# A change to a kernel

A Trainium2 kernel in raw Bass. Each change is traced through the code before it is run; then its result is given, and at the end why.

## The inputs

From the reference program:

~~~python
kernel_name = 'mk_metaformer_d2_conv_nhwc256_r2_1051cb'
~~~

The reference program's inputs, by name, type and shape:

~~~text
x: float32 [4, 112, 112, 128]
L0_conv_w_qkv: float32 [128, 384]
L0_conv_q_bias: float32 [128]
L0_conv_v_bias: float32 [128]
L0_conv_scale: float32 [8, 1, 1]
L0_conv_cpb_w1: float32 [2, 256]
L0_conv_cpb_b1: float32 [256]
L0_conv_cpb_w2: float32 [256, 8]
L0_conv_w_proj: float32 [128, 128]
L0_conv_b_proj: float32 [128]
L0_ffn_attention_mask: float32 [8, 1, 1, 2048]
L0_ffn_wr: float32 [128, 1]
L0_ffn_br: float32 [1]
L0_ffn_w1: float32 [128, 512]
L0_ffn_b1: float32 [512]
L0_ffn_w2: float32 [512, 128]
L0_ffn_b2: float32 [128]
L1_conv_w: float32 [3, 3, 128, 128]
L1_ffn_W_gat: float32 [128, 16]
L1_ffn_att_src: float32 [4, 4]
L1_ffn_att_dst: float32 [4, 4]
L1_ffn_b_gat: float32 [16]
L1_ffn_ln_gamma: float32 [16]
L1_ffn_ln_beta: float32 [16]
L1_ffn_W1: float32 [4, 128, 256]
L1_ffn_b1: float32 [4, 256]
L1_ffn_W2: float32 [4, 256, 128]
L1_ffn_b2: float32 [4, 128]
L1_ffn_edge_index: int32 [2, 524288]
~~~

## The kernel

This version passes the check below. Parts that the changes do not touch are left out, as marked.

~~~python
from contextlib import ExitStack
import numpy as np
import concourse.bass as bass
from concourse import mybir
F32 = mybir.dt.float32
BF16 = mybir.dt.bfloat16
I32 = mybir.dt.int32
ALU = mybir.AluOpType
ACT = mybir.ActivationFunctionType
AX_X = mybir.AxisListType.X
P = 128
B, H, W, C = 4, 112, 112, 128
M = B * H * W
# ... lines 14 to 31 left out
WIN, SHIFT, HEADS, HD = 8, 4, 8, 16
PAIRS = M // P
PPS = 7
STRIPS = PAIRS // PPS
SPI = H // WIN
GRP = 4
VW = 2 * HD + 2
QK_EPS = 1.55e-05
TINY = 1e-30
class Bias:
    T, HID = (2 * WIN - 1) ** 2, 256
    def __init__(self, nc, ctx, d, tables):
        def sb(name, shape, dt=F32):
            return ctx.enter_context(nc.sbuf_tensor("mb_" + name, shape, dt))
# ... lines 46 to 50 left out
        self.bias, self.masks = sb("bias", [P, HEADS, WIN * WIN]), sb("masks", [P, 4, WIN * WIN])
        self.full = sb("full", [P, 4, HEADS, WIN * WIN])
        self.sem = {n: ctx.enter_context(nc.semaphore("mb_" + n)) for n in
                    ("loaded", "masks_in", "hidden", "relu", "table", "exp", "sig", "bt_out", "spread", "bias_in", "sum", "full_out")}
    def sync(self, sp):
        d, sem, T, bt_dram, bias_dram = self.d, self.sem, self.T, self.tables["bt"], self.tables["bias"]
# ... lines 57 to 63 left out
        with sp.Fori(0, WIN) as qr:
            with sp.Fori(0, WIN) as qc:
                at = (7 - qr) * 15 + (7 - qc)
                src = bass.AP(bt_dram.tensor, at, [[T, HEADS], [15, WIN], [1, WIN]])
                dst = bass.AP(bias_dram.tensor, (qr * WIN + qc) * 512, [[64, HEADS], [8, WIN], [1, WIN]])
                sp.dma_start(dst, src).then_inc(sem["spread"], 16)
        sp.wait_ge(sem["spread"], 16 * WIN * WIN)
        for w in range(2):
            sp.dma_start(self.bias[64 * w:64 * w + 64, :, :].rearrange("p h k -> p (h k)"), bias_dram).then_inc(sem["bias_in"], 16)
# ... lines 73 to 76 left out
    def tensor(self, pe, banks):
# ... lines 78 to 82 left out
        for m in range(2):
            last = nc.tensor.matmul(banks[2][0:HEADS, 0:T], self.w2[:, m, :], self.hid[:, m, :], start=m == 0, stop=m == 1)
        last.then_inc(sem["table"], 1)
    def scalar(self, act, banks):
        nc, sem, T = self.nc, self.sem, self.T
        for m in range(2):
            act.wait_ge(sem["hidden"], m + 1)
            nc.scalar.activation(self.hid[:, m, :], banks[m][:, 0:T], ACT.Relu, bias=self.b1[:, m:m + 1]).then_inc(sem["relu"], 1)
        act.wait_ge(sem["table"], 1)
        nc.scalar.activation(self.bt[:, 0, :], banks[2][0:HEADS, 0:T], ACT.Exp, scale=-1.0).then_inc(sem["exp"], 1)
    def sigmoid(self, v):
# ... lines 94 to 97 left out
        nc.vector.reciprocal(bt[:, 0, :], bt[:, 1, :]).then_inc(sem["sig"], 1)
        v.wait_ge(sem["sig"], 2)
        nc.vector.tensor_scalar(bt[:, 2, :], bt[:, 0, :], 16.0, None, ALU.mult).then_inc(sem["sig"], 1)
    def add_masks(self, v):
# ... lines 102 to 104 left out
        for m in range(4):
            mk = self.masks[:, m, :].rearrange("p (o k) -> p o k", o=1).to_broadcast([P, HEADS, WIN * WIN])
            nc.vector.tensor_tensor(self.full[:, m, :, :], self.bias[:, :, :], mk, ALU.add).then_inc(sem["sum"], 1)
def sort_edges(nc, edges, sgn_dram, ident_dram, src_dram, dst_dram, same_dram, first_dram, bias):
    with ExitStack() as ctx:
        def sb(name, shape, dt):
            return ctx.enter_context(nc.sbuf_tensor(name, shape, dt))
        def sem(name):
            return ctx.enter_context(nc.semaphore(name))
# ... lines 114 to 119 left out
        ident = sb("so_ident", [P, P], F32)
# ... lines 121 to 127 left out
        NCH, LOCAL = 8, 12
# ... lines 129 to 144 left out
        with nc.Block() as block:
# ... lines 146 to 156 left out
            def _(sp):
# ... lines 158 to 160 left out
                sp.dma_start(ident[:, :], ident_dram).then_inc(loaded, 16)
                bias.sync(sp)
# ... lines 163 to 168 left out
            def _(act):
                bias.scalar(act, banks)
                act.wait_ge(loaded, 64)
                for item, (s, m, t, f) in zip(plan, at):
                    if item[0] == "flip":
                        _, a, b, k = item
                        act.wait_ge(stepped.sem, s)
                        for c in range(NCH):
                            w = slice(512 * c, 512 * c + 512)
                            nc.scalar.activation(b[:, w], a[:, w], ACT.Copy,
                                                 scale=sgn[:, k - LOCAL:k - LOCAL + 1]).then_inc(scaled.sem, 1)
                    elif item[0] == "turn":
                        _, a, b = item
                        for c in range(0, NCH, 2):
                            act.wait_ge(turned.sem, t + c + 1)
                            nc.scalar.activation(b[:, 512 * c:512 * c + 512], banks[c][:, :], ACT.Copy).then_inc(moved.sem, 1)
            @block.tensor
            def _(pe):
                bias.tensor(pe, banks)
                pe.wait_ge(loaded, 64)
                for item, (s, m, t, f) in zip(plan, at):
# ... lines 190 to 195 left out
                    for c in range(NCH):
                        if f and t // NCH % 2 == 0:
                            pe.wait_ge(scaled.sem, f - NCH + c + 1)
                        for q in range(4):
                            w = slice(512 * c + P * q, 512 * c + P * (q + 1))
                            last = nc.tensor.transpose(banks[c][:, P * q:P * (q + 1)], a[:, w], ident[:, :])
                        last.then_inc(turned.sem, 1)
            @block.vector
            def _(v):
# ... lines 205 to 220 left out
                for n, (item, (s, m, t, f)) in enumerate(zip(plan, at)):
                    if n == 8:
                        bias.sigmoid(v)
                    if n == 50:
                        bias.add_masks(v)
                    if item[0] == "stage":
# ... lines 227 to 232 left out
                        r = slice(None, None, -1) if mirror and d > 1 else slice(None)
# ... lines 234 to 256 left out
        clear(nc, (loaded, stepped.sem, scaled.sem, turned.sem, moved.sem, stored, *bias.sem.values()))
# ... lines 258 to 266 left out
def attention(nc, d, tables, x1_dram, score_sb, stats_sb, search):
    with ExitStack() as ctx:
        def sb(name, shape, dt=F32):
            return ctx.enter_context(nc.sbuf_tensor("at_" + name, shape, dt))
        def ps(name, shape):
            return ctx.enter_context(nc.psum_tensor("at_" + name, shape, F32))
        def sem(name):
            return ctx.enter_context(nc.semaphore("at_" + name))
        ident = sb("ident", [P, P])
        wqkv = sb("wqkv", [P, 3 * C])
        wproj = sb("wproj", [P, C])
# ... lines 278 to 283 left out
        eps = sb("eps", [P, 3])
# ... lines 285 to 290 left out
        x1 = [sb(f"x1{i}", [P, PPS, C]) for i in range(2)]
# ... lines 292 to 299 left out
        wdot = [sb(f"wdot{i}", [P, PPS]) for i in range(2)]
        wtmp = [sb(f"wtmp{i}", [P, 2, PPS]) for i in range(2)]
        junk = [sb(f"junk{i}", [P, C]) for i in range(2)]
        xh = [sb(f"xh{i}", [P, C]) for i in range(2)]
        xT = [sb(f"xT{i}", [P, 2, P]) for i in range(2)]
        xT2 = [t[:, :, :].rearrange("p k c -> p (k c)") for t in xT]
        qk = [sb(f"qk{i}", [P, 2 * P]) for i in range(2)]
        sq = [sb(f"sq{i}", [P, 2 * P]) for i in range(2)]
        nl = [sb(f"nl{i}", [P, 2 * P]) for i in range(2)]
# ... lines 309 to 335 stand in the diff
            for u in range(-4, HALF):
                emit(Step(eng, u, u, 0, 0, True, False))
            with eng.Fori(1, STRIPS // 2 - 1) as i:
                for u in range(HALF):
                    emit(Step(eng, u, i * HALF + u, i * 2, i, False, False))
            for u in range(HALF + 3):
                emit(Step(eng, u, N - HALF + u, STRIPS - 2, STRIPS // 2 - 1, False, True))
        class Step:
            def __init__(self, eng, u, t, s0, i, first, last):
                self.eng, self.u, self.t, self.s0, self.i, self.first, self.last = eng, u, t, s0, i, first, last
            def has(self, off):
                return not (self.first and self.u + off < 0) and not (self.last and self.u + off >= HALF)
            def wait(self, name, off, per=1, k=None):
                if self.has(off):
                    self.eng.wait_ge(S[name], (self.t + off) * per + (per if k is None else k))
            def slot(self, off):
                return (self.u + off) % 2
# ... lines 353 to 355 left out
        with nc.Block() as block:
            @block.sync
            def _(sp):
                for dst, src in ((ident[:, :], d["ident"]), (wqkv[:, :], d["w_qkv"]), (wproj[:, :], d["w_proj"]),
# ... lines 360 to 365 left out
                def emit(p):
                    strip, s, j = p.strip(4)
                    if p.has(4) and j == PPS - 1 and not p.last and p.u + 4 < HALF:
                        p.wait("xh", 4)
                        sp.sem_inc(S["passed_sp"], 1)
# ... lines 371 to 373 left out
                    if p.has(-3) and j == PPS - 1:
                        p.wait("x1", -3)
                        sp.dma_start(x1_dram[bass.ds(strip, 1)].rearrange("o p u c -> (o p) u c"), x1[s][:, :, :]).then_inc(S[f"x_out{s}"], 16)
                pairs_of(sp, emit)
                for s in range(2):
                    sp.wait_ge(S[f"x_out{s}"], 16 * (STRIPS // 2))
            @block.tensor
            def _(pe):
                pe.wait_ge(S["consts_in"], 16 * 8)
                pe.wait_ge(S["setup"], 5)
                nc.tensor.matmul(p_proj, vb_cols[:, :], wproj[:, :], start=True, stop=False)
                nc.tensor.matmul(p_proj, ones[0:1, :], bproj[:, :], start=False, stop=True).then_inc(S["beff_p"], 1)
                pe.wait_ge(S["setup"], 6)
                def emit(p):
# ... lines 388 to 393 stand in the diff
                        p.wait("xT", 3)
                        p.wait("v", 2)
                        for j in range(2):
                            nc.tensor.matmul(p_qkv[:, j, :], wqkv[:, C * j:C * (j + 1)], xT2[r][:, 0:P], start=True, stop=True)
# ... lines 398 to 408 stand in the diff
                                rows = slice(32 * g, 32 * g + 32)
# ... lines 410 to 442 stand in the diff
                        p.wait("pT", -1)
                        for g in range(GRP):
                            mm = nc.tensor.transpose(p_pT[:, g, :], pr[p.slot(0)][:, P * g:P * (g + 1)], ident[:, :])
                        mm.then_inc(S["pTp"], 1)
                pairs_of(pe, emit)
            @block.gpsimd
            def _(pool):
                def emit(p):
                    if p.has(3):
                        r = p.slot(3)
                        p.wait("qk", 3)
                        p.wait("norm", 1)
# ... lines 455 to 462 left out
            def _(act):
                nc.scalar.preload_act_table_set("natural_log_exp_and_others")
                act.wait_ge(S["consts_in"], 16 * 8)
                nc.scalar.activation(kscale[:, 0:1], consts[:, 1:2], ACT.Exp).then_inc(S["ks"], 1)
                act.wait_ge(S["setup"], 5)
                def xrstd(s, strip):
                    act.wait_ge(S["xstat"], 2 * (strip + 1))
                    nc.scalar.activation(lnv[s][:, :], mv[s][:, :, 1], ACT.Ln, bias=eps[:, 0:1]).then_inc(S["xrstd"], 1)
                    act.wait_ge(S["xrstd"], 2 * strip + 1)
                    nc.scalar.activation(rstd[s][:, :], lnv[s][:, :], ACT.Exp, scale=-0.5).then_inc(S["xrstd"], 1)
                def wrstd(s, strip):
                    act.wait_ge(S["wstat"], strip + 1)
                    nc.scalar.activation(wln[s][:, :], wmv[s][:, :, 1], ACT.Ln, bias=eps[:, 1:2]).then_inc(S["wrstd"], 1)
                    act.wait_ge(S["wrstd"], 2 * strip + 1)
                    nc.scalar.activation(wrs[s][:, :], wln[s][:, :], ACT.Exp, scale=-0.5).then_inc(S["wrstd"], 1)
                def emit(p):
                    if p.u == 0 or p.u == -4:
# ... lines 480 to 485 stand in the diff
                        p.wait("qkvp", 3)
                        p.wait("qkn", 1)
                        p.wait("sq", 1)
                        p.wait("outp", -4)
                        nc.scalar.activation(qk[r][:, 0:P], p_qkv[:, 0, :], ACT.Identity, bias=consts[:, 0:1])
                        nc.scalar.activation(qk[r][:, P:2 * P], p_qkv[:, 1, :], ACT.Copy).then_inc(S["qk"], 1)
# ... lines 492 to 513 stand in the diff
                        twice = p_xT.rearrange("p (o c) -> p o c", o=1).to_broadcast([P, 2, P])
                        nc.scalar.activation(xT[p.slot(4)][:, :, :], twice, ACT.Copy).then_inc(S["xT"], 1)
                    if p.has(0):
                        p.wait("pTp", 0)
                        p.wait("outp", -2)
                        nc.scalar.activation(pT[p.slot(0)][:, :, :], p_pT[:, :, :], ACT.Copy).then_inc(S["pT"], 1)
                    if p.has(2):
                        r = p.slot(2)
                        p.wait("qkn", 2)
                        p.wait("scores", 0)
                        for e in range(2):
                            ins = nc.scalar.activation(kn[r][:, :, e, :], qkn[r][:, P:2 * P].rearrange("p (w k) -> p w k", w=2),
                                                       ACT.Copy, scale=kscale[:, 1 + e:2 + e])
# ... lines 527 to 531 left out
                    for off in (-4, -3) if p.last and p.u == HALF + 2 else (-4,):
                        strip, s, j = p.strip(off)
                        if j == PPS - 1 and p.has(off):
                            wrstd(s, strip)
                pairs_of(act, emit)
            @block.vector
            def _(v):
                nc.vector.memset(eps[:, 0:1], 1e-6)
                nc.vector.memset(eps[:, 1:2], 1e-5)
                nc.vector.memset(eps[:, 2:3], TINY)
# ... lines 542 to 552 stand in the diff
                v.wait_ge(S["setup"], 3)
                v.wait_ge(S["ks"], 1)
                nc.vector.tensor_scalar(nswr[:, 1:2], nswr[:, 0:1], -1.0, None, ALU.mult)
                for e in range(2):
                    nc.vector.tensor_scalar(kscale[:, 1 + e:2 + e], kscale[:, 0:1], consts[:, 2 + e:3 + e], None, ALU.mult).then_inc(S["setup"], 1)
                v.wait_ge(S["beff_p"], 1)
                nc.vector.tensor_copy(beff[:, :], p_proj).then_inc(S["setup"], 1)
                v.wait_ge(S["setup"], 6)
                def stats(s, strip):
                    v.wait_ge(S[f"x_in{s}"], (strip // 2 + 1) * 16 if isinstance(strip, int) else (strip >> 1) * 16 + 16)
# ... lines 563 to 566 left out
                    v.sem_inc(S["passed"], 1)
# ... lines 568 to 570 left out
                def residual(s):
                    be = beff[:, :].rearrange("p (o c) -> p o c", o=1).to_broadcast([P, PPS, C])
                    nc.vector.tensor_tensor(xb[s][:, :, :], xs[s][:, :, :], be, ALU.add).then_inc(S["xb"], 1)
                def score(s, strip):
                    v.wait_ge(S["wrstd"], 2 * (strip + 1))
                    nc.vector.scalar_tensor_tensor(wtmp[s][:, 0, :], wmv[s][:, :, 0], nswr[:, 1:2], wdot[s][:, :],
                                                   ALU.mult, ALU.add).then_inc(S["score"], 1)
                    v.wait_ge(S["score"], 3 * strip + 1)
                    nc.vector.tensor_tensor(wtmp[s][:, 1, :], wtmp[s][:, 0, :], wrs[s][:, :], ALU.mult).then_inc(S["score"], 1)
                    v.wait_ge(S["score"], 3 * strip + 2)
                    nc.vector.tensor_copy(stats_sb[:, bass.ds(strip * PPS, PPS), 0], wmv[s][:, :, 0])
                    nc.vector.tensor_copy(stats_sb[:, bass.ds(strip * PPS, PPS), 1], wrs[s][:, :])
                    nc.vector.tensor_scalar(score_sb[:, bass.ds(strip * PPS, PPS)], wtmp[s][:, 1, :], consts[:, 4:5], None,
                                            ALU.add).then_inc(S["score"], 1)
                def emit(p):
# ... lines 586 to 588 left out
                    if p.has(0):
# ... lines 590 to 592 left out
                        p.wait("prob", -2)
                        bias = bm[:, bass.ds(last_row(v, strip) * 2 + int(j == PPS - 1), 1), :].rearrange("p o (g k) -> p (o g) k", g=GRP)
                        nc.vector.tensor_tensor(lg[q][:, :, :].rearrange("p (g e) k -> p g (e k)", g=GRP),
                                                p_s[:, :, 0:P], bias, ALU.add).then_inc(S["logit"], 1)
                    if p.has(0):
                        p.wait("logit", 0, 3, 1)
                        nc.vector.tensor_reduce(mx[q][:, :], lg[q][:, :, :], AX_X, ALU.max).then_inc(S["logit"], 1)
                        p.wait("logit", 0, 3, 2)
                        top = mx[q][:, :].rearrange("p (h o) -> p h o", o=1).to_broadcast([P, HEADS, 64])
                        nc.vector.tensor_tensor(lm[q][:, :, :], lg[q][:, :, :], top, ALU.subtract).then_inc(S["logit"], 1)
                    if p.has(4):
                        strip, s, j = p.strip(4)
                        if j == 0 or p.u == -4:
                            v.wait_ge(S["xrstd"], 2 * (strip + 1))
# ... lines 607 to 621 stand in the diff
                        p.wait("qk", 2)
# ... lines 623 to 628 stand in the diff
                        if j == 0 and not (p.first and p.u - 3 < HALF):
                            v.wait_ge(S[f"x_out{s}"], (p.s0 >> 1) * 16)
                        nc.vector.tensor_tensor(x1[s][:, j, :], p_proj, xb[s][:, j, :], ALU.add).then_inc(S["x1"], 1)
                        p.wait("x1", -3)
                        nc.vector.tensor_tensor_reduce(out=junk[p.slot(-3)][:, :], in0=x1[s][:, j, :], in1=wr[:, :], scale=1.0, scalar=0.0,
                                                       op0=ALU.mult, op1=ALU.add, accum_out=wdot[s][:, j:j + 1])
                        nc.vector.bn_stats(wst[s][:, j, :], x1[s][:, j, :]).then_inc(S["dot"], 1)
                        if j == PPS - 1:
                            p.wait("dot", -3)
                            v.sem_inc(S["passed"], 1)
                            for j in range(PPS):
                                ins = nc.vector.bn_aggr(wmv[s][:, j, :], wst[s][:, j, :])
                            ins.then_inc(S["wstat"], 1)
                            if p.last and p.u == HALF + 2:
                                score(s, strip)
# ... lines 644 to 648 left out
                    if j == 4 and not (p.first and p.u < PPS) and p.u < HALF:
                        score(1 - s, strip - 1)
# ... lines 651 to 668 left out
def select_tokens(nc, d, score_sb, gate_sb, spans):
    with ExitStack() as ctx:
        def sb(name, shape, dt=F32):
            return ctx.enter_context(nc.sbuf_tensor("se_" + name, shape, dt))
# ... lines 673 to 763 left out
    def has(self, off):
        return not isinstance(self.t, int) or 0 <= self.t + off < self.count
    def wait(self, name, off, per=1, k=None):
        if self.has(off):
            self.eng.wait_ge(self.sems[name], (self.t + off) * per + (per if k is None else k))
# ... lines 769 to 775 left out
    def slot(self, off):
        return (self.u + off) % 2
# ... lines 778 to 785 left out
def image_rows(nc, strip, half, rows):
# ... lines 787 to 792 left out
    return nc.s_assert_within(row, 0, B * PADW - rows, skip_runtime_bounds_check_because="strip < STRIPS")
# ... lines 794 to 801 left out
def routed_ffn(nc, d, x1_dram, x2_dram, stats_sb, gate_sb, pixels):
    HID = 4 * C
    with ExitStack() as ctx:
        def sb(name, shape, dt=F32):
            return ctx.enter_context(nc.sbuf_tensor("ff_" + name, shape, dt))
        def two(name, shape, dt=F32):
            return [sb(f"{name}{i}", shape, dt) for i in range(2)]
        def ps(name, shape, dt=F32):
            return ctx.enter_context(nc.psum_tensor("ff_" + name, shape, dt))
        ident = sb("ident", [P, P])
# ... lines 812 to 817 left out
        x1, t1, t12, x2 = (two(n, [P, PPS, C]) for n in ("x1", "t1", "t12", "x2"))
# ... lines 819 to 828 left out
        p_t = [ps(f"p_t{i}", [P, 512]) for i in range(2)]
        p_h = [ps(f"p_h{i}", [P, 512]) for i in range(2)]
        p_y = [ps(f"p_y{i}", [P, 4, P]) for i in range(2)]
        p_q = ps("p_q", [P, 1024], BF16)
        p_o0 = ps("p_o0", [P, 512])
        p_o = [p_o0[:, :], p_h[0][:, 0:3 * P]]
        S = {n: ctx.enter_context(nc.semaphore("ff_" + n)) for n in (
            "consts_in", "ready", "x_in0", "x_in1", "x_out0", "x_out1", "t1", "t12", "trp", "tT", "hp", "hT", "op", "yT", "yp",
            "x2", "stat", "ve", "rstd", "xq", "xi", "qp", "pix", "passed")}
        groups = ((0, 4), (4, 7))
        with nc.Block() as block:
            @block.sync
            def _(sp):
                for dst, src in ((ident[:, :], d["ident"]), (w1[:, :], d["f_w1"]), (w2[:, :, :], d["f_w2"]),
                                 (b1[:, :], d["f_b1"]), (b2[:, :], d["f_b2"].rearrange("o c -> c o"))):
                    sp.dma_start(dst, src).then_inc(S["consts_in"], 16)
                def emit(p):
                    if p.has(2):
                        p.wait("t1", 0)
                        p.wait("t12", 0)
                        sp.dma_start(x1[p.slot(2)][:, :, :], x1_dram[bass.ds(p.t + 2, 1)].rearrange("o p u c -> (o p) u c")).then_inc(S[f"x_in{p.slot(2)}"], 16)
# ... lines 850 to 861 left out
            def _(pe):
                pe.wait_ge(S["consts_in"], 16 * 5)
                pe.wait_ge(S["ready"], 1)
                def emit(p):
                    if p.has(0):
# ... lines 867 to 879 left out
                        for g, (a, b) in enumerate(groups):
                            p.wait("hT", 0, 8, 4 * g + 4)
                            p.wait("yT", -1, 2, g + 1)
                            for m in range(4):
                                mm = nc.tensor.matmul(p_o[g], w2[:, m, :], hT[g][:, m, :], start=m == 0, stop=m == 3)
                            mm.then_inc(S["op"], 1)
                    if p.has(1):
                        for g, (a, b) in enumerate(groups):
                            p.wait("t1", 1)
                            p.wait("tT", 0, 2, g + 1)
                            for j in range(a, b):
                                mm = nc.tensor.transpose(p_t[g][:, P * (j - a):P * (j - a + 1)], t1[p.slot(1)][:, j, :], ident[:, :])
                            mm.then_inc(S["trp"], 1)
                    if p.has(-1):
                        p.wait("xi", -1)
                        p.wait("pix", -2)
                        for j in range(PPS):
                            mm = nc.tensor.transpose(p_q[:, P * j:P * (j + 1)], xi[p.slot(-1)][:, j, :], identb[:, :])
                        mm.then_inc(S["qp"], 1)
                    if p.has(0):
                        for g, (a, b) in enumerate(groups):
                            p.wait("yT", 0, 2, g + 1)
                            p.wait("x2", -1, 2, g + 1)
                            for j in range(a, b):
                                mm = nc.tensor.transpose(p_y[g][:, j - a, :], yT[g][:, P * (j - a):P * (j - a + 1)], ident[:, :])
                            mm.then_inc(S["yp"], 1)
                trips(pe, S, STRIPS, 2, 1, 1, emit)
            @block.gpsimd
            def _(pool):
                def emit(p):
                    if p.has(1):
# ... lines 911 to 913 left out
                        nc.gpsimd.tensor_tensor(t12[s][:, :, :], x1[s][:, :, :], t1[s][:, :, :], ALU.add).then_inc(S["t12"], 1)
# ... lines 915 to 920 left out
            def _(act):
                act.wait_ge(S["consts_in"], 16 * 5)
                def emit(p):
                    if p.has(0):
                        s = p.slot(0)
                        for n in range(8):
# ... lines 927 to 930 left out
                            nc.scalar.activation(hT[h][:, m, :], p_h[n % 2][:, 0:512 - P * h], ACT.Gelu_apprx_tanh, bias=b1[:, m:m + 1]).then_inc(S["hT"], 1)
                        for g in range(2):
                            p.wait("op", 0, 2, g + 1)
                            p.wait("yp", -1, 2, g + 1)
                            nc.scalar.activation(yT[g][:, :], p_o[g], ACT.Identity, bias=b2[:, 0:1]).then_inc(S["yT"], 1)
# ... lines 936 to 940 left out
                    if p.has(-1):
                        p.wait("qp", -1)
                        q = p_q[:, 0:PPS * P].rearrange("p (k r c) -> p r k c", k=14, r=WIN)
                        for hf in range(2):
                            rows = pixels[:, bass.ds(image_rows(nc, p.t - 1, hf, 6) + 1, SHIFT), :]
# ... lines 946 to 1000 left out
                        v.sem_inc(S["passed"], 1)
# ... lines 1002 to 1010 left out
HROWS = ROWS // 2
# ... lines 1012 to 1014 left out
def convolve(nc, d, pixels, x2_dram, x3_dram, tT_dram, rec_dram, recs_dram, start_dram, adst_dram):
    with ExitStack() as ctx:
        def sb(name, shape, dt=F32):
            return ctx.enter_context(nc.sbuf_tensor("co_" + name, shape, dt))
        def two(name, shape, dt=F32):
            return [sb(f"{name}{i}", shape, dt) for i in range(2)]
        def ps(name, shape, dt=F32):
            return ctx.enter_context(nc.psum_tensor("co_" + name, shape, dt))
        ident = sb("ident", [P, P])
# ... lines 1024 to 1030 left out
        eps = sb("eps", [P, 1])
# ... lines 1032 to 1052 left out
        S = {**own, **dict(zip(("sc0", "sc1"), d["soft"][13:15]))}
        with nc.Block() as block:
# ... lines 1055 to 1084 left out
            def _(pe):
                pe.wait_ge(S["consts_in"], 16 * 5)
                pe.wait_ge(S["first"], 1)
                for b in range(B):
                    mm = nc.tensor.transpose(p_f[:, b, :], first_f[:, b, :], ident[0:H, 0:H])
                mm.then_inc(S["firstp"], 1)
                pe.wait_ge(S["wq"], 7)
                def turn(p, h):
                    p.wait("xc", 0, 2, h + 1)
                    p.wait("x3", -1, 2, h + 1)
                    for r in range(HROWS):
                        mm = nc.tensor.transpose(p_x[h][:, r, :], xc[h][:, r, :], ident[:, :])
                    mm.then_inc(S["px"], 1)
                def emit(p):
                    if p.has(0):
                        s = p.slot(0)
                        p.wait("win", 0)
                        for h in range(2):
                            p.wait("xc", -1, 2, h + 1)
                            for k in range(TAPS):
                                dy, dx = k // 3, k % 3
                                mm = nc.tensor.matmul(p_c[h][:, :, :], wq[:, k, :], win[s][:, h, dy:dy + HROWS, dx:dx + W],
# ... lines 1107 to 1109 left out
                    if p.has(-1):
                        s = p.slot(-1)
                        p.wait("t", -1)
                        for h in range(2):
                            p.wait("tT", -2, 2, h + 1)
                            for r in range(HROWS):
                                mm = nc.tensor.transpose(p_t[h][:, r, :], t[s][:, HROWS * h + r, :], ident[0:W, 0:W])
# ... lines 1117 to 1119 left out
                    if p.has(-1):
# ... lines 1121 to 1123 left out
                        for r in range(ROWS):
                            mm = nc.tensor.matmul(p_r[:, r, :], tT[s][:, r, :], wcat[:, :], start=True, stop=True)
# ... lines 1126 to 1135 left out
                        pool.sem_inc(S["passed"], 1)
                        p.wait("rec", -1)
                        pool.sem_inc(S["passed"], 1)
# ... lines 1139 to 1147 left out
            def _(act):
                act.wait_ge(S["consts_in"], 16 * 5)
                nc.scalar.activation(wt[:, :, :], w[:, :, :], ACT.Tanh).then_inc(S["tanh"], 1)
                def emit(p):
                    if p.has(1):
                        s = p.slot(1)
                        p.wait("conv", -1, 2)
                        for h in range(2):
                            rows = bass.ds(image_rows(nc, p.t + 1, h, HROWS + 2), HROWS + 2)
# ... lines 1157 to 1183 left out
            def _(v):
# ... lines 1185 to 1212 left out
                def emit(p):
                    if p.has(0):
# ... lines 1215 to 1217 left out
                        for h in range(2):
                            rr = slice(HROWS * h, HROWS * h + HROWS)
# ... lines 1220 to 1226 left out
                        v.sem_inc(S["passed"], 1)
# ... lines 1228 to 1249 left out
class Search:
    def __init__(self, nc, ctx, d, dst_dram, first_dram):
        def sb(name, shape, dt=F32):
            return ctx.enter_context(nc.sbuf_tensor("es_" + name, shape, dt))
# ... lines 1254 to 1265 left out
        self.S = {**self.own, **dict(zip(("first0", "first1", "block0", "block1"), d["soft"][0:4]))}
    def load(self):
        nc, d = self.nc, self.d
        with ExitStack() as ctx:
            ident, diag, ones = (ctx.enter_context(nc.sbuf_tensor("es_" + n, [P, P], F32)) for n in ("ident", "diag", "ones"))
# ... lines 1271 to 1290 left out
    def wait(self, eng, name, at, per, k=None, back=0):
        item = at[0] * 2 + at[1] - back
        if not isinstance(item, int) or item >= 0:
            eng.wait_ge(self.S[name], item * per + (per if k is None else k))
# ... lines 1295 to 1302 left out
        pool.sem_inc(self.S["passed"], 1)
# ... lines 1304 to 1310 left out
        pool.sem_inc(self.S["passed"], 1)
# ... lines 1312 to 1320 left out
        s, S, vec = at[1] % 2, self.S, self.nc.vector
# ... lines 1322 to 1332 left out
        s, S, vec = at[1] % 2, self.S, self.nc.vector
# ... lines 1334 to 1345 left out
        s, S, vec = at[1] % 2, self.S, self.nc.vector
# ... lines 1347 to 1354 left out
class Spans:
    def __init__(self, nc, ctx, rp_sb, rp_dram, rps_dram, start_dram, end_dram, adst_dram, carry_dram):
        def sb(name, shape, dt=F32):
            return ctx.enter_context(nc.sbuf_tensor("sp_" + name, shape, dt))
# ... lines 1359 to 1365 left out
        self.saved, self.copied, self.loaded, step, self.stored = self.sems = [
            ctx.enter_context(nc.semaphore("sp_" + n)) for n in ("saved", "copied", "loaded", "step", "stored")]
# ... lines 1368 to 1412 left out
EXPERTS = 4
# ... lines 1414 to 1427 left out
        self.use = 0 if self.early else i + 1 if k < EARLY else i
        self.second = not self.early and isinstance(i, int) and i == 0
    def wait(self, eng, sem, per, k, back=0):
        if isinstance(self.seq, int):
            if (self.seq - back) * per + k > 0:
                eng.wait_ge(sem, (self.seq - back) * per + k)
        else:
            eng.wait_ge(sem, (self.seq - back) * per + k)
# ... lines 1436 to 1444 left out
def graph_and_experts(nc, d, src_dram, dst_dram, same_dram, first_dram, rec_dram, adst_dram, tT_dram, scan_dram, carry_dram, y_dram):
    with ExitStack() as ctx:
        def sb(name, shape, dt=F32):
            return ctx.enter_context(nc.sbuf_tensor("gr_" + name, shape, dt))
        def two(name, shape, dt=F32):
            return [sb(f"{name}{i}", shape, dt) for i in range(2)]
        def ps(name, shape, dt=F32):
            return ctx.enter_context(nc.psum_tensor("gr_" + name, shape, dt))
        ident = sb("ident", [P, P])
# ... lines 1454 to 1473 left out
        heads, tails, prior, after = (sb(n, [P, CH]) for n in ("heads", "tails", "before", "after"))
# ... lines 1475 to 1490 left out
        S = {**own, **dict(zip(("ga0", "ga1", "gb0", "gb1", "head_in", "carried"), d["soft"][5:11]))}
        with nc.Block() as block:
            @block.sync
            def _(sp):
# ... lines 1495 to 1504 left out
                def store_experts(b):
                    b.wait(sp, S["z"], 1, 1)
                    for q in range(4):
                        rows = bass.AP(y_dram.tensor, b.tokens * (EXPERTS * C) + 32 * q,
# ... lines 1509 to 1544 left out
                        pool.sem_inc(S["passed"], 1)
# ... lines 1546 to 1558 left out
            def _(pe):
                pe.wait_ge(S["consts_in"], 16 * 9)
                def experts(b):
# ... lines 1562 to 1565 left out
                    for x in range(EXPERTS):
                        b.wait(pe, S["yb"], EXPERTS, x + 1, 1)
                        b.wait(pe, S["hT"], 8, 2 * x + 2)
                        for k in range(2):
                            mm = nc.tensor.matmul(p_y[x][:, :], w2[:, 2 * x + k, :], hT[:, 2 * x + k, :], start=k == 0, stop=k == 1)
# ... lines 1571 to 1579 left out
                for k in range(3):
                    mm = nc.tensor.transpose(p_e[:, k, :], ends[:, k, :], ident[:, :])
                mm.then_inc(S["endp"], 1)
                pe.wait_ge(S["end"], 12)
                for k, tile in enumerate((cm, cs)):
                    mm = nc.tensor.transpose(p_c[:, k, :], tile[:, 0:P], ident[0:20, 0:20])
# ... lines 1586 to 1736 left out
def combine(nc, d, end_dram, scan_dram, carry_dram, recs_dram, x3_dram, y_dram, out_dram):
    with ExitStack() as ctx:
        def sb(name, shape, dt=F32):
            return ctx.enter_context(nc.sbuf_tensor("cb_" + name, shape, dt))
# ... lines 1741 to 1746 left out
        eps = sb("eps", [P, 1])
# ... lines 1748 to 1760 left out
        S = {n: ctx.enter_context(nc.semaphore("cb_" + n)) for n in (
            "consts_in", "set", "in0", "in1", "xy0", "xy1", "pre", "f", "sq", "act", "sum", "prod", "out0", "out1", "passed", "passed_sp")}
# ... lines 1763 to 1777 left out
                        sp.sem_inc(S["passed_sp"], 1)
# ... lines 1779 to 1782 left out
                        sp.sem_inc(S["passed_sp"], 1)
# ... lines 1784 to 1793 left out
                    sp.sem_inc(S["passed_sp"], 1)
# ... lines 1795 to 1809 left out
                        pool.sem_inc(S["passed"], 1)
# ... lines 1811 to 1813 left out
                        pool.sem_inc(S["passed"], 1)
# ... lines 1815 to 1958 left out
def shape_tables():
# ... lines 1960 to 1965 left out
    for row in range(2):
        for col in range(2):
            for w in range(2):
                rr = region if row else np.zeros(WIN, int)
# ... lines 1970 to 1987 left out
def metaformer(nc, d, out_dram):
# ... lines 1989 to 1995 left out
    x1, x2, x3 = dram("x1", (STRIPS, P, PPS, C)), dram("x2", (STRIPS, W, WIN, C)), dram("x3", (M, C))
# ... lines 1997 to 2000 left out
    with ExitStack() as ctx:
        score = ctx.enter_context(nc.sbuf_tensor("score", [P, PAIRS], F32))
# ... lines 2003 to 2009 left out
        pixels = ctx.enter_context(nc.sbuf_tensor("pixels", [P, B * PADW, PADW], BF16))
# ... lines 2011 to 2066 left out
~~~

## The check

Each version is built for the chip and then run in the instruction-level simulator with its race detector on. The run must end, and the outputs must be finite and agree with the reference within bounds. A version can fail by a data race, a semaphore race, a deadlock, NaN or inf, wrong values, a read of memory that it has not written, or a refusal by the build. The simulator fills memory that was never written with NaN and refuses most reads of bytes that still belong to an earlier tile.

## Change 1, to the kernel above

~~~diff
--- before.py
+++ after.py
@@ -309,27 +309,27 @@
         rs = [sb(f"rs{i}", [P, 2 * P]) for i in range(2)]
         qkn = [sb(f"qkn{i}", [P, 2 * P]) for i in range(2)]
         kn = [sb(f"kn{i}", [P, 2, 2, 64]) for i in range(2)]
-        vbd = [sb(f"vbd{i}", [P, 2, GRP, VW]) for i in range(PPS)]
+        vbd = [sb(f"vbd{i}", [P, 2, GRP, 2 * HD]) for i in range(PPS)]
         lg = [sb(f"lg{i}", [P, HEADS, 64]) for i in range(2)]
         lm = [sb(f"lm{i}", [P, HEADS, 64]) for i in range(2)]
         mx = [sb(f"mx{i}", [P, HEADS]) for i in range(2)]
         pr = [sb(f"pr{i}", [P, HEADS * 64]) for i in range(2)]
         pT = [sb(f"pT{i}", [P, GRP, P]) for i in range(2)]
-        rc = [sb(f"rc{i}", [P, HEADS]) for i in range(2)]
-        on = [sb(f"on{i}", [P, C]) for i in range(2)]
-        oT = [sb(f"oT{i}", [P, P]) for i in range(2)]
+        ld = [sb(f"ld{i}", [P, P]) for i in range(2)]
+        rc = [sb(f"rc{i}", [P, P]) for i in range(2)]
+        oT = [sb(f"oT{i}", [P, P]) for i in range(PPS)]
+        heads2 = sb("heads2", [P, 2, HD])
         p_s = ps("p_s", [P, GRP, 512])
         p_proj = p_s[:, 1, P:P + C]
-        p_O = p_s[:, 0, P:P + GRP * VW].rearrange("p (g v) -> p g v", g=GRP)
         p_n = ps("p_n", [P, 512])
+        p_den, p_xT = p_n[:, 256:384], p_n[:, 384:512]
         p_qkv = ps("p_qkv", [P, 4, P])
-        p_tr = ps("p_tr", [P, 512])
-        p_xT, p_oT = p_tr[:, 0:P], p_tr[:, 192:320]
+        p_O = ps("p_O", [P, P])
         p_pT = ps("p_pT", [P, GRP, P])
         S = {n: sem(n) for n in (
             "consts_in", "setup", "ks", "beff_p", "x_in0", "x_in1", "x_out0", "x_out1", "xstat", "xrstd", "xb",
             "xh", "xTp", "xT", "qkvp", "qk", "v", "sq", "norm", "rs", "qkn", "kn", "scores",
-            "logit", "prob", "pTp", "pT", "outp", "on", "oTp", "oT", "proj", "x1", "dot", "wstat", "wrstd", "score", "passed", "passed_sp")}
+            "logit", "prob", "pTp", "pT", "outp", "den", "oT", "proj", "x1", "dot", "wstat", "wrstd", "score", "passed", "passed_sp")}
         N = PAIRS
         HALF = 2 * PPS
         def pairs_of(eng, emit):
@@ -388,6 +388,8 @@
                     if p.has(2):
                         p.wait("sq", 2)
                         p.wait("rs", 1, 2, 1)
+                        p.wait("den", -2, 2, 1)
+                        p.wait("xT", 3)
                         nc.tensor.matmul(p_n[:, 0:256], same_head[:, :], sq[p.slot(2)][:, :], start=True, stop=True).then_inc(S["norm"], 1)
                     if p.has(3):
                         r = p.slot(3)
@@ -398,11 +400,24 @@
                         for j in range(2):
                             mm = nc.tensor.matmul(p_qkv[:, 2 + j, :], xT2[r][:, 64 * j:64 * j + P], wqkv[:, 2 * C:3 * C], start=True, stop=True)
                         mm.then_inc(S["qkvp"], 1)
+                    if p.has(-1):
+                        r = p.slot(-1)
+                        vb = vbd[(p.u - 1) % PPS]
+                        p.wait("pT", -1)
+                        p.wait("v", -1)
+                        p.wait("oT", -2)
+                        p.wait("rs", 2, 2, 1)
+                        for g in range(GRP):
+                            rows = slice(32 * g, 32 * g + 32)
+                            for w in range(2):
+                                nc.tensor.matmul(p_O[rows, 64 * w:64 * w + 64], vb[:, w, g, :], pT[r][:, g, 64 * w:64 * w + 64], start=True, stop=True)
+                        for g in range(GRP):
+                            mm = nc.tensor.matmul(p_den[32 * g:32 * g + 32, :], heads2[:, :, :].rearrange("p e c -> p (e c)"), pT[r][:, g, :], start=True, stop=True)
+                        mm.then_inc(S["outp"], 1)
                     if p.has(1):
                         r = p.slot(1)
                         p.wait("kn", 1)
                         p.wait("logit", 0, 3, 1)
-                        p.wait("on", -2, 2)
                         p.wait("x1", -4)
                         for w in range(2):
                             for g in range(GRP):
@@ -410,33 +425,17 @@
                                 mm = nc.tensor.matmul(p_s[64 * w:64 * w + 64, g, 0:P], qkn[r][rows, 64 * w:64 * w + 64],
                                                       kn[r][rows, w, :, :], start=True, stop=True)
                         mm.then_inc(S["scores"], 1)
-                    if p.has(-1):
-                        r = p.slot(-1)
-                        vb = vbd[(p.u - 1) % PPS]
-                        p.wait("pT", -1)
-                        p.wait("v", -1)
-                        p.wait("logit", 0, 3, 1)
-                        p.wait("on", -2, 2)
-                        for w in range(2):
-                            for g in range(GRP):
-                                mm = nc.tensor.matmul(p_O[64 * w:64 * w + 64, g, :], pT[r][:, g, 64 * w:64 * w + 64],
-                                                      vb[:, w, g, :], start=True, stop=True)
-                        mm.then_inc(S["outp"], 1)
                     if p.has(-3):
                         p.wait("oT", -3)
                         p.wait("logit", 0, 3, 1)
                         p.wait("x1", -4)
-                        nc.tensor.matmul(p_proj, oT[p.slot(-3)][:, :], wproj[:, :], start=True, stop=True).then_inc(S["proj"], 1)
-                    if p.has(-2):
-                        p.wait("on", -2, 2)
-                        p.wait("xT", 3)
-                        p.wait("oT", -3)
-                        nc.tensor.transpose(p_oT, on[p.slot(-2)][:, :], ident[:, :]).then_inc(S["oTp"], 1)
+                        nc.tensor.matmul(p_proj, oT[(p.u - 3) % PPS][:, :], wproj[:, :], start=True, stop=True).then_inc(S["proj"], 1)
                     if p.has(4):
                         r = p.slot(4)
                         p.wait("xh", 4)
                         p.wait("xT", 3)
-                        p.wait("oT", -3)
+                        p.wait("rs", 2, 2, 1)
+                        p.wait("den", -1, 2, 1)
                         nc.tensor.transpose(p_xT, xh[r][:, :], ident[:, :]).then_inc(S["xTp"], 1)
                     if p.has(0):
                         p.wait("prob", 0)
@@ -480,6 +479,13 @@
                         nc.scalar.preload_act_table_set("natural_log_exp_and_others")
                     if p.u == -4 and p.first:
                         xrstd(0, 0)
+                    if p.has(2):
+                        r = p.slot(2)
+                        p.wait("norm", 2)
+                        nc.scalar.activation(nl[r][:, :], p_n[:, 0:256], ACT.Ln, bias=eps[:, 2:3]).then_inc(S["rs"], 1)
+                        p.wait("rs", 2, 2, 1)
+                        p.wait("qkn", 0)
+                        nc.scalar.activation(rs[r][:, :], nl[r][:, :], ACT.Exp, scale=-0.5).then_inc(S["rs"], 1)
                     if p.has(3):
                         r = p.slot(3)
                         vb = vbd[(p.u + 3) % PPS]
@@ -492,22 +498,17 @@
                         pv = p_qkv[:, 2:4, :].rearrange("p w (g k) -> p w g k", g=GRP)
                         nc.scalar.activation(vb[0:64, :, :, 0:16], pv[0:64, :, :, 0:16], ACT.Copy)
                         nc.scalar.activation(vb[64:128, :, :, 16:32], pv[64:128, ::-1, :, 16:32], ACT.Copy).then_inc(S["v"], 1)
-                    if p.has(2):
-                        r = p.slot(2)
-                        p.wait("norm", 2)
-                        nc.scalar.activation(nl[r][:, :], p_n[:, 0:256], ACT.Ln, bias=eps[:, 2:3]).then_inc(S["rs"], 1)
-                        p.wait("rs", 2, 2, 1)
-                        p.wait("qkn", 0)
-                        nc.scalar.activation(rs[r][:, :], nl[r][:, :], ACT.Exp, scale=-0.5).then_inc(S["rs"], 1)
+                    if p.has(-1):
+                        r = p.slot(-1)
+                        p.wait("outp", -1)
+                        nc.scalar.activation(ld[r][:, :], p_den, ACT.Ln).then_inc(S["den"], 1)
+                        p.wait("den", -1, 2, 1)
+                        p.wait("oT", -3)
+                        nc.scalar.activation(rc[r][:, :], ld[r][:, :], ACT.Exp, scale=-1.0).then_inc(S["den"], 1)
                     if p.has(0):
                         p.wait("logit", 0, 3)
                         p.wait("pTp", -2)
                         nc.scalar.activation(pr[p.slot(0)][:, :], lm[p.slot(0)][:, :, :].rearrange("p h k -> p (h k)"), ACT.Exp).then_inc(S["prob"], 1)
-                    if p.has(-2):
-                        p.wait("oTp", -2)
-                        p.wait("xTp", 4)
-                        p.wait("proj", -4)
-                        nc.scalar.activation(oT[p.slot(-2)][:, :], p_oT, ACT.Copy).then_inc(S["oT"], 1)
                     if p.has(4):
                         p.wait("xTp", 4)
                         p.wait("qkvp", 2)
@@ -542,11 +543,11 @@
                 nc.vector.memset(ones[:, :], 1.0)
                 for i in range(PPS):
                     nc.vector.memset(vbd[i][:, :, :, :], 0.0)
+                nc.vector.memset(heads2[:, :, :], 0.0)
                 nc.vector.memset(vb_cols[:, :], 0.0).then_inc(S["setup"], 1)
                 v.wait_ge(S["setup"], 1)
-                for i in range(PPS):
-                    nc.vector.memset(vbd[i][0:64, :, :, 32:33], 1.0)
-                    nc.vector.memset(vbd[i][64:128, :, :, 33:34], 1.0)
+                for e in range(2):
+                    nc.vector.memset(heads2[64 * e:64 * e + 64, e, :], 1.0)
                 v.wait_ge(S["consts_in"], 16 * 8)
                 nc.vector.tensor_scalar(vb_cols[:, :], vb_cols[:, :], consts[:, 5:6], None, ALU.add).then_inc(S["setup"], 1)
                 nc.vector.tensor_reduce(nswr[:, 0:1], wr[:, :], AX_X, ALU.add).then_inc(S["setup"], 1)
@@ -607,15 +608,6 @@
                         p.wait("xTp", 2)
                         nc.vector.tensor_scalar(xh[p.slot(4)][:, :], xs[s][:, j, :], mv[s][:, j, 0:1], rstd[s][:, j:j + 1],
                                                 ALU.subtract, ALU.mult).then_inc(S["xh"], 1)
-                    if p.has(-1):
-                        r = p.slot(-1)
-                        p.wait("outp", -1)
-                        p.wait("oTp", -3)
-                        nc.vector.reciprocal(rc[r][:, :].rearrange("p (g e) -> p g e", g=GRP), p_O[:, :, 32:34]).then_inc(S["on"], 1)
-                        p.wait("on", -1, 2, 1)
-                        rr = rc[r][:, :].rearrange("p (g e o) -> p g e o", g=GRP, o=1).to_broadcast([P, GRP, 2, HD])
-                        nc.vector.tensor_tensor(on[r][:, :].rearrange("p (g e c) -> p g e c", g=GRP, e=2),
-                                                p_O[:, :, 0:32].rearrange("p g (e c) -> p g e c", e=2), rr, ALU.mult).then_inc(S["on"], 1)
                     if p.has(2):
                         r = p.slot(2)
                         p.wait("rs", 2, 2)
@@ -623,6 +615,12 @@
                         p.wait("scores", 0)
                         p.wait("kn", 0)
                         nc.vector.scalar_tensor_tensor(qkn[r][:, :], rs[r][:, :], QK_EPS ** -0.5, qk[r][:, :], ALU.min, ALU.mult).then_inc(S["qkn"], 1)
+                    if p.has(-1):
+                        r = p.slot(-1)
+                        p.wait("outp", -1)
+                        p.wait("den", -1, 2)
+                        p.wait("proj", -1 - PPS)
+                        nc.vector.tensor_tensor(oT[(p.u - 1) % PPS][:, :], p_O[:, :], rc[r][:, :], ALU.mult).then_inc(S["oT"], 1)
                     if p.has(-3):
                         strip, s, j = p.strip(-3)
                         p.wait("proj", -3)
~~~

### Trace

1. The hunks in order.
 - Allocations: `vbd` narrows from 34 to 32 columns. `ld`, `heads2` and a [P,P] `rc` appear, `on` goes, and `oT` grows to 7 slots. PSUM: `p_O` leaves bank 0 of `p_s` for its own tensor, `p_tr` goes, and `p_den` and `p_xT` become columns 256:384 and 384:512 of `p_n`. Semaphores: `on` and `oTp` go, `den` comes.
 - PE norm: two more waits.
 - PE attention output: moved before scores and transposed, with a new denominator matmul.
 - PE scores: the `on` wait goes. The oT transpose goes, proj reads `oT[(p.u - 3) % PPS]`, and xT waits on `rs` and `den`.
 - ACT: the `rs` block moves first, a Ln/Exp of `p_den` is added, and the oT copy goes.
 - DVE: `heads2` memsets are added, the reciprocal block goes, and a multiply into `oT` is added.

2. Layout of the new matmuls. `vb[:, w, g, :]` is [128,32], `pT[r][:, g, 64w:64w+64]` is [128,64], and the output is [32,64] in `p_O[32g:32g+32, 64w:...]`. Rows of `pT` are (e, key). `vb` is nonzero at rows 0:64 × columns 0:16 and at rows 64:128 × columns 16:32, so the output row is 32g+16e+c. That is the channel order the old `on` had, and the column is token 64w+q. Proj then computes `oT.T @ wproj`, as before. `heads2` has ones at rows 64e:64e+64, column group e, so `p_den` row 32g+16e+c holds the sum for head 2g+e, per token. The values match element for element.

3. Who writes `heads2` before its first read? A full memset to 0.0 precedes the `vb_cols` memset that raises `setup` to 1. DVE waits for 1 and then writes both halves with 1.0. Later DVE instructions raise `setup`, and PE waits for 6 before the loop. The rows start at partitions 0 and 64. Only `vbd` regions zeroed by memset go unwritten by ACT. Both tensors are fully written.

4. Operands. The output starts are partitions 0, 32, 64 and 96 with M=32, which the Trainium skill's TensorE page permits as column tiles. The DVE multiply has one PSUM input (`p_O`) and one SBUF input (`rc`). ACT reads PSUM in fp32. Every new matmul uses start=True and none accumulates, so clearing bits in the shared `p_n` bank harms no open group. Legal.

5. Bank of `p_n`: can PE write while ACT reads it? The three writes in trip t are norm(t+2), den(t-1) and xT(t+4); all readers are on ACT.
 - Before norm(t+2), unread earlier writes could be norm(t+1), den(t-2) and xT(t+3). The waits are `rs` 1, `den` -2 and `xT` 3. At t=20: rs ≥ 43, den ≥ 37, xT ≥ 24. These are exactly the three reads.
 - Before den(19): norm(22) is covered by rs ≥ 45, den(18) by oT ≥ 19, since DVE writes oT(18) after den reached 38. xT(23) was already waited for.
 - Before xT(24): rs ≥ 45, den ≥ 39 and xT ≥ 24 cover all three.

6. Edges of the same bank. First: at u=-4 only xT(0) is written. At u=-2 norm(0) waits for xT(1), which exists. At u=1 den(0) skips oT -2, and no den preceded it. Last, HALF=14: item index 13's xT is written at u=9, and norm at u=10 waits on it through `xT` 3. Norm for index 13 comes at u=11, where the den block waits for its rs. From u=12 norm is absent, but den still waits for oT -2. No reader is left uncovered.

7. `p_O`: PE writes item t-1 after oT(t-2), the sole reader of the previous contents. DVE reads after `outp` -1, placed on the last PE matmul of the block. Is the 512-byte `p_O` alone in its bank? The sizes are p_s 4 banks, p_n 1, p_qkv 1, p_O 512 bytes and p_pT 2 KiB. Packed tightly, `p_pT` would share a bank with `p_O`, and PE transposes would meet the DVE read. The allocator's rounding is not printed. The convolution writes the whole of `p_c[h][:, :, :]`, HROWS rows of 112 floats, by one matmul. At most 4 rows fit 512 columns, so each tensor is at most 1792 bytes, and two packed neighbours would cross a bank. That points to bank rounding, though the allocation lines are left out; a residual risk remains.

8. Ring `oT`: DVE writes (u-1)%7 and PE reads (u-3)%7. HALF=14 is a multiple of 7, so item index mod 7 is preserved between trips. The write for t-1 overwrites t-8, and `p.wait("proj", -1 - PPS)` waits for exactly proj(t-8). At t=20: slot 5, the previous item is 12, and proj ≥ 13. In the first section u<8 skips the wait, where the slots are new.

9. Rings `rc` and `ld`: Exp for t-1 overwrites `rc` of t-3, after `oT` -3. `ld` is written by Ln and read by Exp behind `den` k=1. The next overwrite is later in the strict ACT FIFO, behind further waits. `den` rises twice per item, ACT only. `vbd` reuse still waits `outp` -4, the item seven behind t+3. `pT` reuse waits `outp` -2, now covering both readers since the increment is on the den matmul.

10. The removed `on` waits before scores and proj guarded `p_O` in bank 0. With `p_O` gone, readers of `p_s` are logit(t) and x1(t-4); both are still awaited. Could DVE read logit(t+1) in bank 1 during proj(t-3)? DVE waits for proj(t-3) in trip t before reaching trip t+1's logit.

11. Cycle check at trip t. PE norm uses sq of the earlier trip; ACT rs follows. PE qkv, then ACT qk/v. PE output needs pT(t-1), rs(t+2) and oT(t-2), all available. ACT den needs outp(t-1) and oT(t-3). DVE logit needs scores(t), from the previous PE trip. Scores(t+1) needs kn(t+1) and logit(t). xT(t+4) needs xh and den(t-1), both reachable. ACT prob needs logit(t), then xT, pT and kn. DVE qkn needs rs(t+2), qk, kn(t) and scores(t). DVE oT needs den(t-1), then x1 needs proj(t-3). No edge points back.

12. Numbers. Logits have their maximum subtracted, so a denominator lies in [1,64]. Ln is finite, Exp(-ln) is the reciprocal, and both functions share the loaded set. SBUF growth per partition is ld 1024 + rc 960 - on 1024 + oT 2560 + heads2 128 - vbd 448 = 3200 bytes; the total cannot be formed.

13. Weighing. No certain fault was met. The riskiest access is PE's writing of `p_den` and `p_xT` into the bank ACT reads for the norms; the lines `p.wait("rs", 2, 2, 1)`, `p.wait("den", -1, 2, 1)` and `p.wait("xT", 3)` close it. Placement of the small `p_O` and the 3200 bytes are the remaining uncertainties. The forecast is a pass.

Verdict before the run: it passes the check (chance of passing: 84 in 100).

### Result

The version passed the check. It also gave the right result on a Trainium2 chip.

## Why change 1 passed

A near version failed with a data race:

~~~text
PsumBankConflict: PSUM bank conflict (core 0): Activation READ(at_p_n) and the earlier PE WRITE(at_p_n) both use PSUM bank 4, partitions 0-31, and nothing orders them: the earlier instruction is PE instruction #467 and engine Activation is only synchronized with PE instructions through #462.
Prior Instruction I-1882 :  PE Matmult wait:S[at_xT]>=2 out=[dt.float32@at_p_n_set+384:[[512, 128], [1, 128]]] in=[dt.float32@at_ident_set:[[128, 128], [1, 128]], dt.float32@at_xh0_set:[[128, 128], [1, 128]]] start_tensor_calc=True stop_tensor_calc=True is_transpose=True tile_size=(128, 128) tile_position=(0, 0)  update:S[at_xTp]++1
[cut]
~~~

From that version to this one:

~~~diff
--- before.py
+++ after.py
@@ -435,4 +435,5 @@
                         p.wait("xh", 4)
                         p.wait("xT", 3)
+                        p.wait("rs", 2, 2, 1)
                         p.wait("den", -1, 2, 1)
                         nc.tensor.transpose(p_xT, xh[r][:, :], ident[:, :]).then_inc(S["xTp"], 1)
~~~

The riskiest place is the single PSUM bank of `p_n`. It now holds the norm columns 0:256, `p_den` and `p_xT`, all written by PE and read by ACT. The wait chain before `nc.tensor.transpose(p_xT, ...)` includes `p.wait("rs", 2, 2, 1)`. This holds the transpose until ACT's Ln has read the norm just written.

The near version lacks only that line. Its message names the pair: PE's transpose into `at_p_n_set+384` with `wait:S[at_xT]>=2`, and an ACT read of `at_p_n`, both in bank 4, partitions 0-31. `p.wait("xT", 3)` gives 2 at t=-2. There PE issues norm(0) and then transposes xT(2), so the ACT read is very likely Ln of norm(0). At that trip `p.has(-1)` is false, so the `den` wait and the output block with its own `rs` wait are both absent. The restored line waits for `rs` >= 1.

From u=1 of the first section the output block's `rs` wait comes earlier on PE and covers the same read. The line is thus decisive in the prologue, t=-2 to 0.

The rule comes from the message, and the Trainium skill's PSUM page agrees: two engines on one bank and quadrant conflict even at disjoint columns.

The trace in hindsight. The forecast was right. Step 5 decided it, with its counts 43, 37, 24, 45, 19 and 39 all correct, and step 13 names the deciding line. Step 6 checked edges but not the transposes at u=-2 to 0, where no `den` wait exists and `rs` alone protects norm(0) to norm(2); its conclusion holds.

Step 10 is false in "The removed `on` waits before scores and proj": proj had no `on` wait. The removed ones on PE stood before scores, the output block and the oT transpose.

Step 7 rested on a guess about bank rounding, and step 12 left the space total open. The pass settles that the build fits and that no bank conflict arose at `p_O`; the chip run gave the right result.

To carry over. When results read by another engine are packed into one PSUM bank, check each write against every pending read of that bank, disjoint columns included. Do this separately for the prologue trips, where a conditional block and its waits are absent.
